# A change to a kernel

A Trainium2 kernel in Tile. Each change is traced through the code before it is run; then its result is given, and at the end why.

## The inputs

From the reference program:

~~~python
kernel_name = 'mk_gnn_ffn_d2_gnn_r8_2027c5'
~~~

The reference program's inputs, by name, type and shape:

~~~text
x: float32 [1250, 512]
src: int32 [41250]
dst: int32 [41250]
L0_gnn_wc: float32 [512, 512]
L0_gnn_wn: float32 [512, 512]
L0_gnn_bias: float32 [512]
L0_ffn_ln_g: float32 [512]
L0_ffn_ln_b: float32 [512]
L0_ffn_Wq: float32 [512, 512]
L0_ffn_Wk: float32 [512, 512]
L0_ffn_Wv: float32 [512, 512]
L0_ffn_Wo: float32 [512, 512]
L0_ffn_qn_g: float32 [64]
L0_ffn_kn_g: float32 [64]
L0_ffn_gate_W: float32 [512, 8]
L0_ffn_gate_b: float32 [8]
L0_ffn_W1: float32 [8, 512, 256]
L0_ffn_b1: float32 [8, 256]
L0_ffn_W2: float32 [8, 256, 512]
L0_ffn_b2: float32 [8, 512]
L1_gnn_W_self: float32 [512, 512]
L1_gnn_W_neigh: float32 [512, 512]
L1_gnn_bias: float32 [512]
L1_gnn_gamma: float32 [512]
L1_gnn_beta: float32 [512]
L1_ffn_pos_w: float32 [512, 1, 3]
L1_ffn_pos_b: float32 [512]
L1_ffn_qkv_w: float32 [1536, 512]
L1_ffn_qkv_b: float32 [1536]
L1_ffn_wo_w: float32 [512, 512]
L1_ffn_wo_b: float32 [512]
~~~

## The kernel

This version passes the check below. Parts that the changes do not touch are left out, as marked.

~~~python
from contextlib import ExitStack
import concourse.bass as bass
import concourse.tile as tile
from concourse import bass_isa, mybir
from concourse._compat import with_exitstack
from concourse.bass import ds
from concourse.masks import make_identity
F32 = mybir.dt.float32
F16 = mybir.dt.float16
BF16 = mybir.dt.bfloat16
F32R = mybir.dt.float32r
U16 = mybir.dt.uint16
# ... lines 13 to 16 left out
N = 1250
P = 125
T = N // P
D = 512
K = D // 128
H = 8
DH = D // H
# ... lines 24 to 28 left out
G = NCK // GC
# ... lines 30 to 33 left out
BANK = 50
# ... lines 35 to 38 left out
LOWEST = -3.0e38
@with_exitstack
def tile_general(ctx: ExitStack, tc: tile.TileContext, a: dict, out: bass.AP):
    nc = tc.nc
    PSUM = bass.MemoryType.PSUM
# ... lines 44 to 46 left out
    work = ctx.enter_context(tc.tile_pool(name="work", bufs=2))
# ... lines 48 to 73 left out
    with (
        tc.tile_pool(name="edges", bufs=1) as ix,
        tc.tile_pool(name="onehot", bufs=4) as oh,
        tc.tile_pool(name="ps_adj", bufs=2, space=PSUM) as ps_adj,
    ):
# ... lines 79 to 113 left out
        nc.gpsimd.affine_select(
            out=causal, in_=causal, compare_op=ALU.is_ge, fill=LOWEST, base=0,
# ... lines 116 to 137 left out
        below = ix.tile([G, T], F32, name="below")
        nc.vector.tensor_scalar(live, low, d_max, None, op0=ALU.is_le)
        nc.vector.tensor_scalar(below, low, float(P), d_min, op0=ALU.add, op1=ALU.is_gt)
        nc.vector.tensor_mul(live, live, below)
        g_rest = ix.tile([G, 1], F32, name="g_rest")
        nc.vector.tensor_scalar(g_rest, g_end, -1.0, float(NCK + GC), op0=ALU.mult, op1=ALU.add)
        marks = ix.tile([G, 2, T], F32, name="marks")
        nc.vector.tensor_scalar(marks[:, 0, :], live, g_rest, None, op0=ALU.mult)
        nc.vector.tensor_scalar(marks[:, 1, :], live, g_end, None, op0=ALU.mult)
# ... lines 147 to 149 left out
        nc.vector.tensor_scalar(first, tops[0:1, 0, :], -1.0, float(NCK), op0=ALU.mult, op1=ALU.add)
# ... lines 151 to 155 left out
        for m in range(T):
# ... lines 157 to 174 left out
            for j, (t0, t1) in enumerate(CHUNKS):
                n = (t1 - t0) * P
                nc.tensor.matmul(acc[j][:, :n], zero[:, :P], zero[:, :n], start=False, stop=True)
                nc.scalar.copy(AT[:, m, span(t0, t1)], acc[j][:, :n])
# ... lines 179 to 188 left out
    def norm(dest, x):
# ... lines 190 to 194 left out
        nc.vector.tensor_scalar(rs, mv[:, 1:2], EPS, None, op0=ALU.add)
        nc.vector.reciprocal(rs, rs)
        nc.scalar.sqrt(rs, rs)
        nc.vector.tensor_scalar(dest, x, mv[:, 0:1], rs, op0=ALU.subtract, op1=ALU.mult)
# ... lines 199 to 206 left out
    with tc.tile_pool(name="g0", bufs=1) as g0:
        hT = g0.tile([128, K, N], F32, name="hT")
        nb = g0.tile([P, T, D], F32, name="nb")
        for t in range(T):
# ... lines 211 to 213 left out
            nc.scalar.copy(hT[:, :, span(t, t + 1)], transposed(h))
            ps = ps_mm()
            product(ps[:P], hT, t, w_n)
            nc.scalar.copy(nb[:, t, :], ps[:P])
        for t in range(T):
# ... lines 219 to 230 left out
            nc.vector.scalar_tensor_tensor(X[:, t, :], agg[:P], rc, u, op0=ALU.mult, op1=ALU.add)
    atf_pool.__exit__(None, None, None)
    def attention_out(o, sums, t):
        r = work.tile([P, H], F32, name="r")
        nc.vector.reciprocal(r, sums)
        o_sb = work.tile([P, H, DH], F32, tag="heads", name="o_sb")
        nc.vector.tensor_mul(o_sb, o[:P].rearrange("p (h d) -> p h d", h=H),
                             r[:, :, None].to_broadcast([P, H, DH]))
        oT = work.tile([128, K, P], F32, tag="xT4", name="oT")
        nc.scalar.copy(oT, transposed(o_sb.rearrange("p h d -> p (h d)")))
        return oT
    def weighted_values(o, h, probs, V, n_tiles, ap):
        pT = ap.tile([P, T, P], F32, name="pT")
        for t0 in range(0, n_tiles, 4):
# ... lines 245 to 248 left out
            nc.scalar.copy(pT[:, t0:t1, :], ps[:P, : (t1 - t0) * P].rearrange("p (t n) -> p t n", n=P))
        for t in range(n_tiles):
            nc.tensor.matmul(o[:P, h * DH : (h + 1) * DH], pT[:, t, :], V[:, t, h * DH : (h + 1) * DH],
                             start=(t == 0), stop=(t == n_tiles - 1))
    def attend(scores, values, finish):
        steps = [(i, h) for i in range(T) for h in range(H)]
        made = {steps[0]: scores(*steps[0])}
        for n, (i, h) in enumerate(steps):
            if n + 1 < len(steps):
                made[steps[n + 1]] = scores(*steps[n + 1])
            values(i, h, made.pop((i, h)))
# ... lines 260 to 266 left out
    with tc.tile_pool(name="qkv0", bufs=1) as qkv0:
# ... lines 268 to 270 left out
        for t in range(T):
# ... lines 272 to 277 left out
            for k in range(K):
                nc.scalar.activation(hT[:, k, :], ps[:, k, :], AF.Identity,
                                     bias=ln_b[:, k : k + 1], scale=ln_g[:, k : k + 1])
            for w, g, dest in ((w_q, qn_g, qT), (w_k, kn_g, kT)):
# ... lines 282 to 286 left out
                nc.vector.tensor_reduce(ss, sq.rearrange("p (h d) -> p h d", h=H), AX.X, ALU.add)
                nc.vector.tensor_scalar(ss, ss, 1e-12, None, op0=ALU.add)
                nc.vector.reciprocal(ss, ss)
                nc.scalar.sqrt(ss, ss)
                xn = work.tile([P, H, DH], F32, tag="heads", name="xn")
                nc.vector.tensor_mul(xn, ps[:P].rearrange("p (h d) -> p h d", h=H),
                                     ss[:, :, None].to_broadcast([P, H, DH]))
                nc.vector.tensor_scalar(dest[:, :, span(t, t + 1)], transposed(xn.rearrange("p h d -> p (h d)")),
                                        g, 1.0 if dest is qT else float(DH) ** 0.5, op0=ALU.mult, op1=ALU.mult)
            ps = ps_mm()
            product(ps[:P], hT, 0, w_v)
            nc.scalar.copy(V[:, t, :], ps[:P])
        w_o = load_w(a["Wo"], "w_o")
        experts = {0: load_expert(0), 1: load_expert(1)}
        with tc.tile_pool(name="att0", bufs=2) as at0:
            row_state = {}
            def scores0(i, h):
                if h == 0:
                    sums = work.tile([P, H], F32, name="sums")
                    row_state[i] = (ps_o(), sums)
                sums = row_state[i][1]
                j, b = h // 2, h % 2 * DH
                n = (i + 1) * P
                s = at0.tile([P, N], F32, name="s")
                for t0 in range(0, i + 1, 4):
                    t1 = min(t0 + 4, i + 1)
                    ps = ps_mm()
                    nc.tensor.matmul(ps[:P, : (t1 - t0) * P], qT[b : b + DH, j, span(i, i + 1)],
                                     kT[b : b + DH, j, span(t0, t1)], start=True, stop=True)
                    if t1 == i + 1:
                        if t1 - 1 > t0:
                            nc.scalar.copy(s[:, span(t0, i)], ps[:P, : (i - t0) * P])
                        nc.vector.tensor_add(s[:, span(i, i + 1)], ps[:P, span(i - t0, i - t0 + 1)], causal)
                    else:
                        nc.scalar.copy(s[:, span(t0, t1)], ps[:P, : (t1 - t0) * P])
                nm = at0.tile([P, 1], F32, name="nm")
                nc.vector.tensor_reduce(nm, s[:, :n], AX.X, ALU.max, negate=True)
                nc.scalar.activation(s[:, :n], s[:, :n], AF.Exp, bias=nm, accum_out=sums[:, h : h + 1])
# ... lines 325 to 327 left out
            def finish0(i):
                oT = attention_out(*row_state.pop(i), i)
# ... lines 330 to 336 left out
    with tc.tile_pool(name="moe", bufs=2) as moe:
        gate = moe.tile([P, T, E], F32, name="gate", bufs=1)
        for t in range(T):
# ... lines 340 to 345 left out
            nm = moe.tile([P, 1], F32, name="nm")
            nc.vector.tensor_reduce(nm, g, AX.X, ALU.max, negate=True)
            total = moe.tile([P, 1], F32, name="total")
            nc.scalar.activation(g, g, AF.Exp, bias=nm, accum_out=total)
            nc.vector.reciprocal(total, total)
            nc.vector.tensor_scalar(gate[:, t, :], g, total, None, op0=ALU.mult)
# ... lines 352 to 358 left out
        for e in range(E):
            if e + 2 < E:
                experts[e + 2] = load_expert(e + 2)
            elif e + 2 == E:
# ... lines 363 to 365 left out
            w1, w2 = experts.pop(e)
            hid = moe.tile([128, FF // 128, N], F32, name="hid")
            for f in range(FF // 128):
                for t0, t1 in CHUNKS:
# ... lines 370 to 375 left out
                    nc.scalar.activation(hid[:, f, span(t0, t1)], ps[:, :n], AF.Gelu_apprx_tanh,
                                         bias=b1[:, c : c + 1])
            for t in range(T):
# ... lines 379 to 382 left out
                nc.vector.scalar_tensor_tensor(X[:, t, :], ps[:P], gate[:, t, e : e + 1], X[:, t, :],
                                               op0=ALU.mult, op1=ALU.add)
    y_pool.__exit__(None, None, None)
    with tc.tile_pool(name="g1", bufs=1) as g1, tc.tile_pool(name="adj", bufs=2) as adj:
# ... lines 387 to 389 left out
        for t in range(T):
            h = work.tile([P, D], F32, name="h")
            norm(h, X[:, t, :])
            nc.scalar.copy(hT[:, :, span(t, t + 1)], transposed(h))
            ps = ps_mm()
            product(ps[:P], hT, t, w_m)
            nc.scalar.copy(nb[:, t, :], ps[:P])
        for t in range(T):
            at = adj.tile([P, N], F32, name="at")
            nc.gpsimd.tensor_copy(at, ATu[:, t, :])
            deg = work.tile([P, 1], F32, name="rc")
            nc.vector.tensor_reduce(deg, at, AX.X, ALU.add)
# ... lines 402 to 404 left out
            for t0, t1 in CHUNKS:
# ... lines 406 to 408 left out
                nc.scalar.copy(ad[:, t0:t1, :], ps[:P, : (t1 - t0) * P].rearrange("p (t n) -> p t n", n=P))
# ... lines 410 to 416 left out
            nc.vector.scalar_tensor_tensor(u, agg[:P], deg, u, op0=ALU.mult, op1=ALU.add)
# ... lines 418 to 424 left out
    with tc.tile_pool(name="qkv1", bufs=1) as qkv1:
# ... lines 426 to 428 left out
        with tc.tile_pool(name="conv", bufs=1) as conv:
# ... lines 430 to 433 left out
            for t in range(T):
# ... lines 435 to 437 left out
                nc.scalar.copy(hT[:, :, 1 + t * P : 1 + (t + 1) * P], transposed(h))
            for k in range(K):
                c = xT[:, k, :]
                nc.vector.tensor_scalar(c, hT[:, k, 1 : N + 1], pos_w[:, k, 1:2], pos_b[:, k : k + 1],
                                        op0=ALU.mult, op1=ALU.add)
                nc.vector.scalar_tensor_tensor(c, hT[:, k, 0:N], pos_w[:, k, 0:1], c, op0=ALU.mult, op1=ALU.add)
                nc.vector.scalar_tensor_tensor(c, hT[:, k, 2 : N + 2], pos_w[:, k, 2:3], c,
                                               op0=ALU.mult, op1=ALU.add)
                nc.gpsimd.tensor_add(c, c, hT[:, k, 1 : N + 1])
            for w, dest, c0, by in ((w_q, qT, 0, float(D) ** -0.5), (w_k, kT, K, 1.0)):
                for f in range(K):
                    for t0, t1 in CHUNKS:
# ... lines 450 to 454 left out
                        nc.vector.tensor_scalar(dest[:, f, span(t0, t1)], ps[:, :n], qk_b[:, c0 + f : c0 + f + 1],
                                                by, op0=ALU.add, op1=ALU.mult)
# ... lines 457 to 461 left out
        with tc.tile_pool(name="att1", bufs=2) as at1:
            row_state = {}
            def scores1(i, h):
                if h == 0:
                    sums = work.tile([P, H], F32, name="sums")
                    row_state[i] = (ps_o(), sums)
                sums = row_state[i][1]
                j, b = h // 2, h % 2 * DH
                s = at1.tile([P, N], F32, name="s1")
                for t0, t1 in CHUNKS:
                    ps = ps_mm()
                    nc.tensor.matmul(ps[:P, : (t1 - t0) * P], qT[b : b + DH, j, span(i, i + 1)],
                                     kT[b : b + DH, j, span(t0, t1)], start=True, stop=True)
                    nc.scalar.copy(s[:, span(t0, t1)], ps[:P, : (t1 - t0) * P])
                best = at1.tile([P, TOPK], F32, name="best")
                rest = at1.tile([P, N], F32, name="rest")
                nc.vector.max(out=best[:, 0:8], in_=s)
                nc.vector.match_replace(out=rest, in_to_replace=best[:, 0:8], in_values=s, imm_value=LOWEST)
                nc.vector.max(out=best[:, 8:16], in_=rest)
                nc.vector.match_replace(out=rest, in_to_replace=best[:, 8:16], in_values=rest, imm_value=LOWEST)
                nm = at1.tile([P, 1], F32, name="nm1")
                nc.vector.tensor_scalar(nm, best[:, 0:1], -1.0, None, op0=ALU.mult)
                nc.scalar.activation(s, s, AF.Exp, bias=nm)
                nc.vector.scalar_tensor_tensor(s, rest, LOWEST, s, op0=ALU.is_equal, op1=ALU.mult,
                                               accum_out=sums[:, h : h + 1])
                return s
            def values1(i, h, probs):
                weighted_values(row_state[i][0], h, probs, V, T, at1)
            def finish1(i):
                oT = attention_out(*row_state.pop(i), i)
                ps = ps_sm()
                for k in range(K):
                    nc.tensor.matmul(ps[:P], oT[:, k, :], w_o[:, k, :], start=(k == 0), stop=(k == K - 1))
                nc.vector.tensor_add(X[:, i, :], X[:, i, :], ps[:P])
                nc.sync.dma_start(out[span(i, i + 1), :], X[:, i, :])
            attend(scores1, values1, finish1)
# ... lines 498 to 504 left out
def tile_usual(ctx: ExitStack, tc: tile.TileContext, a: dict, out: bass.AP):
    nc = tc.nc
    PSUM = bass.MemoryType.PSUM
    def pool(name, bufs, side="right"):
# ... lines 509 to 517 left out
    EVEN, ODD = slice(0, DH), slice(DH, 128)
# ... lines 519 to 545 left out
    def stats(pool, x):
# ... lines 547 to 551 left out
        nc.vector.tensor_scalar(rs, mv[:, 1:2], EPS, None, op0=ALU.add)
# ... lines 553 to 555 left out
    def normed(dest, x, mv, rs):
        nc.vector.tensor_scalar(dest, x, mv[:, 0:1], rs, op0=ALU.subtract, op1=ALU.mult)
    def norm(dest, x):
        normed(dest, x, *stats(work, x))
    def split(hi, lo, ps):
        nc.scalar.copy(hi, ps)
# ... lines 562 to 604 left out
    nc.gpsimd.affine_select(
        out=causal, in_=causal, compare_op=ALU.is_ge, fill=LOWEST, base=0,
# ... lines 607 to 621 left out
    nc.vector.tensor_scalar(tile_s, src_f, -(P - 1) / 2.0, 1.0 / P, op0=ALU.add, op1=ALU.mult)
    nc.vector.tensor_scalar(tile_s, tile_s, MAGIC, MAGIC, op0=ALU.add, op1=ALU.subtract)
    for i in range(2):
        nc.vector.scalar_tensor_tensor(key[:, :, i], loc, float(T), tile_s, op0=ALU.mult, op1=ALU.add)
        nc.vector.scalar_tensor_tensor(loc_s[:, :, i], tile_s, -float(P), src_f, op0=ALU.mult, op1=ALU.add)
# ... lines 627 to 631 left out
    with (
        tc.tile_pool(name="ps_adj", bufs=4, space=PSUM) as ps_adj,
        tc.tile_pool(name="ps_g0", bufs=3, space=PSUM) as ps_g0,
    ):
# ... lines 636 to 646 left out
        def clear_banks(r):
            for b in sorted({b for q in range(ROUND) for b in touched.get(r * ROUND + q, ())} - opened):
                opened.add(b)
                banks[b] = ps_adj.tile([128, BANK * T], F32, name="bank")
                nc.scalar.copy(banks[b], zero)
        def counts(r, L, R):
            for q in range(ROUND):
                c = r * ROUND + q
                w0 = first_dst(c)
                for b in touched[c]:
                    d0, d1 = max(w0, b * BANK), min(w0 + WIN, (b + 1) * BANK)
                    nc.tensor.matmul(banks[b][:, (d0 - b * BANK) * T : (d1 - b * BANK) * T], L[:, q, :],
                                     R[:, q, (d0 - w0) * T : (d1 - w0) * T], start=False, stop=(c == final[b]),
                                     skip_group_check=True)
        def keep_counts(r):
            for b in sorted(banks):
                if final[b] < (r + 1) * ROUND:
                    got = banks.pop(b)[:P].rearrange("p (d s) -> p s d", s=T)
                    nc.scalar.copy(CT[:, :, b * BANK : (b + 1) * BANK], got)
# ... lines 666 to 668 left out
        def node_norm(t):
            mv, rs = hs[t]
            hs[t] = g0t.tile([P, D], F32, name="h0", bufs=2)
            nc.vector.tensor_scalar(hs[t], X[:, t, :], mv[:, 0:1], rs, op0=ALU.subtract, op1=ALU.mult)
        def node_turn(t):
            ps = ps_g0.tile([128, 512], F32, tag="tp", name="ps_tp0", bufs=1)
            h = hs.pop(t)
# ... lines 676 to 678 left out
            nc.scalar.copy(hTs[t], ps[:, : K * P].rearrange("p (k n) -> p k n", k=K))
# ... lines 680 to 697 left out
        final = {b: max(c for c in touched if b in touched[c]) for b in range(N // BANK)}
# ... lines 699 to 702 left out
        for r in range(rounds):
            if r + 2 < rounds:
                made[r + 2] = one_hots(r + 2)
            while late:
                late.pop(0)()
            clear_banks(r + 1)
            counts(r, *made.pop(r))
            keep_counts(r)
            while order and (order[0][0] <= r or r == rounds - 1):
                _, i, t = order.pop(0)
                steps0[i](t)
        while late:
            late.pop(0)()
# ... lines 716 to 740 left out
    stacks_pool, stacks_p = pool("stacks", 3)
# ... lines 742 to 745 left out
    def adj_turn(t):
# ... lines 747 to 749 left out
        for h in range(2):
# ... lines 751 to 753 left out
            nc.scalar.copy(ads[t][:, 5 * h : 5 * h + 5, :],
# ... lines 755 to 758 left out
    def adj_sum(t):
        nc.gpsimd.tensor_add(X[:, t, :], X[:, t, :], bias0)
        rc = cnts.pop(t)
# ... lines 762 to 764 left out
        ad = ads.pop(t)
        nc.vector.tensor_reduce(part, ad.bitcast(F32), AX.X, ALU.add)
# ... lines 767 to 769 left out
        nc.vector.scalar_tensor_tensor(X[:, t, :], agg[:P], rc, X[:, t, :], op0=ALU.mult, op1=ALU.add)
# ... lines 771 to 777 left out
    def turn0(t):
# ... lines 779 to 781 left out
        ps = transposed(hs.pop(t))
        for k in range(K):
            nc.scalar.activation(hT[:, k, :], ps[:, k, :], AF.Identity,
                                 bias=ln_b[:, k : k + 1], scale=ln_g[:, k : k + 1])
# ... lines 786 to 796 left out
    K2 = qkv0.tile([128, H, N], F32R, name="K2")
    V = qkv0.tile([P, T, D], F32, name="V")
    kn_gs = const.tile([128, 1], F32, name="kn_gs")
    nc.vector.tensor_scalar(kn_gs, kn_g, float(DH) ** 0.5, None, op0=ALU.mult)
    def project0(t, w):
# ... lines 802 to 806 left out
        nc.vector.tensor_reduce(ss, sq.rearrange("p (h d) -> p h d", h=H), AX.X, ALU.add)
        nc.vector.tensor_scalar(ss, ss, 1e-12, None, op0=ALU.add)
# ... lines 809 to 811 left out
    def scaled0(ps, ss):
        xn = work.tile([P, H, DH], F32, tag="heads", name="xn")
        nc.vector.tensor_mul(xn, ps[:P].rearrange("p (h d) -> p h d", h=H),
                             ss[:, :, None].to_broadcast([P, H, DH]))
        return xn
    def keep_q0(t, xn):
        nc.vector.tensor_scalar(qT[:, :, span(t, t + 1)], transposed(xn.rearrange("p h d -> p (h d)")),
                                qn_g, None, op0=ALU.mult)
    def keep_k0(t, xn):
        ps = transposed(xn.rearrange("p h d -> p (h d)"))
        for a_, (own, other) in enumerate(PAIRS):
            hi, lo = (K2[r, a_::2, span(t, t + 1)] for r in (own, other))
            nc.scalar.activation(hi, ps[own], AF.Copy, scale=kn_gs[own])
            nc.vector.scalar_tensor_tensor(lo, ps[own], kn_gs[own], hi.bitcast(F32),
                                           op0=ALU.mult, op1=ALU.subtract)
    steps = [(i, j) for i in (8, 9, 7, 6, 5, 4, 3, 2, 1, 0) for j in range(K)]
    stacks, score, es, pTs, outs, oTs, sums, rest = {}, {}, {}, {}, {}, {}, {}, []
    def on(n):
        return 0 <= n < len(steps)
    def halves0(n):
        if not on(n):
            return
        i, j = steps[n]
        S = stacks[n] = stacks_p.tile([128, 2, 2, P], F32R, name="stacks")
        for a_, (own, other) in enumerate(PAIRS):
            hi, lo = S[own, 0, a_, :], S[own, 1, a_, :]
            q = qT[own, j, span(i, i + 1)]
            nc.scalar.copy(hi, q)
            nc.gpsimd.tensor_sub(lo, q, hi.bitcast(F32))
            nc.sync.dma_start(S[other, 1, a_, :].bitcast(F32), hi.bitcast(F32))
            nc.sync.dma_start(S[other, 0, a_, :].bitcast(F32), lo.bitcast(F32))
    for t in range(T):
# ... lines 844 to 848 left out
        nc.scalar.copy(V[:, t, :], ps[:P])
# ... lines 850 to 857 left out
        hTs.pop(t)
    nc.vector.tensor_reduce(edges, deg, AX.X, ALU.add)
# ... lines 860 to 864 left out
    with (
        tc.tile_pool(name="att0", bufs=2, side="right", reuse_waits="tile") as at0,
        tc.tile_pool(name="ps_s0", bufs=1, space=PSUM, reuse_waits="tile") as ps_s0,
        tc.tile_pool(name="ps_t0", bufs=1, space=PSUM, reuse_waits="tile") as ps_t0,
        tc.tile_pool(name="ps_o0", bufs=1, space=PSUM, reuse_waits="tile") as ps_o0,
    ):
        def scores0(n, a_):
            if not on(n):
                return
            i, j = steps[n]
            ps = score[n, a_] = ps_s0.tile([P, 3 * 512], F32, tag=f"S{a_}", name="S")
            end = (i + 1) * P
            for n0 in range(0, end, 512):
                n1 = min(n0 + 512, end)
                for x in range(2):
                    w = n0 + (n1 - n0 + 1) // 2 * 2
                    nc.tensor.matmul(ps[:, n0:w], stacks[n][:, x, a_, :], K2[:, 2 * j + a_, n0:w],
                                     start=(x == 0), stop=(x == 1))
                    d0 = max(n0, i * P)
                    if x == 0 and d0 < n1:
                        nc.tensor.matmul(ps[:, d0:n1], ident_b[:P, :P], causal[:, d0 - i * P : n1 - i * P],
                                         start=False, stop=False, skip_group_check=True)
        def largest0(n, a_):
            if not on(n):
                return
            s = score[n, a_][:, : (steps[n][0] + 1) * P]
            nm = at0.tile([P, 1], F32, tag=f"nm{a_}", name="nm")
            nc.vector.tensor_reduce(nm, s, AX.X, ALU.max, negate=True)
            score[n, a_] = (s, nm)
        def weights0(n, a_):
            if not on(n):
                return
            if a_ == 0:
                sums[n] = at0.tile([P, 2], F32, name="sums0")
            s, nm = score.pop((n, a_))
            e = es[n, a_] = at0.tile([P, N], F32, tag=f"e{a_}", name="e")
            nc.scalar.activation(e[:, : (steps[n][0] + 1) * P], s, AF.Exp, bias=nm, accum_out=sums[n][:, a_ : a_ + 1])
        def sums_over0(n):
            if not on(n):
                return
            nc.vector.reciprocal(sums[n], sums[n])
            rb = at0.tile([P, 2, DH], F32, name="rb0")
            nc.gpsimd.tensor_copy(rb, sums[n][:, :, None].to_broadcast([P, 2, DH]))
            sums[n] = rb.rearrange("p h d -> p (h d)")
        def turns0(n):
            if not on(n):
                return []
            i, j = steps[n]
            pT = pTs[n] = at0.tile([P, 2, T, P], F32, name="pT")
            def turn(m, a_, t0, t1):
                ps = ps_t0.tile([128, 512], F32, tag="t", name="ps_t0")
                for t in range(t0, t1):
                    nc.tensor.transpose(ps[:P, span(t - t0, t - t0 + 1)], es[n, a_][:, span(t, t + 1)], ident[:P, :P])
# ... lines 918 to 920 left out
                else:
                    nc.scalar.copy(dest, got)
            blocks = [(a_, t0) for a_ in range(2) for t0 in range(0, i + 1, 4)]
            return [lambda m=m, a_=a_, t0=t0: turn(m, a_, t0, min(t0 + 4, i + 1)) for m, (a_, t0) in enumerate(blocks)]
        def values0(n, part):
            if not on(n):
                return
            i, j = steps[n]
            if part == 0:
                outs[n] = ps_o0.tile([128, 512], F32, tag="o", name="O")
                nc.tensor.transpose(outs[n][:, 256 : 256 + P], sums.pop(n), ident[:P, :P])
            for t in range((i + 1) * part // 3, (i + 1) * (part + 1) // 3):
                for a_ in range(2):
                    h = 2 * j + a_
                    nc.tensor.matmul(outs[n][a_ * DH : (a_ + 1) * DH, :P], V[:, t, h * DH : (h + 1) * DH],
                                     pTs[n][:, a_, t, :], start=(t == 0), stop=(t == i))
        def scale0(n):
            if not on(n):
                return
            i, j = steps[n]
            if j == 0:
                oTs[i] = at0.tile([128, K, P], F32, name="oT0")
            R = at0.tile([128, P], F32, name="R0")
            nc.scalar.copy(R, outs[n][:, 256 : 256 + P])
            nc.vector.tensor_mul(oTs[i][:, j, :], outs.pop(n)[:, :P], R)
            if j == K - 1:
                rest.extend((i, f) for f in range(K))
        def project0():
            if rest:
                i, f = rest.pop(0)
                ps = ps_o0.tile([128, 512], F32, tag="o", name="O")
                for k in range(K):
                    nc.tensor.matmul(ps[:, :P], w_o[:, k, f * 128 : (f + 1) * 128], oTs[i][:, k, :],
                                     start=(k == 0), stop=(k == K - 1))
                quarter[0] = (i, f, ps)
        def finish0():
            if quarter[0] is not None:
# ... lines 958 to 962 left out
        for a_ in range(2):
            scores0(0, a_)
        for n in range(len(steps) + 2):
            finish0()
            turns = turns0(n - 1)
            def turn(last=False):
                for f in turns if last else turns[:1]:
                    f()
                del turns[: len(turns) if last else 1]
# ... lines 972 to 991 left out
            turn(last=True)
# ... lines 993 to 996 left out
        while rest or quarter[0]:
# ... lines 998 to 1003 left out
    with tc.tile_pool(name="moe", bufs=2) as moe:
        gate = moe.tile([P, T, E], F32, name="gate", bufs=1)
        for t in range(T):
# ... lines 1007 to 1012 left out
            nm = moe.tile([P, 1], F32, name="nm")
            nc.vector.tensor_reduce(nm, g, AX.X, ALU.max, negate=True)
            total = moe.tile([P, 1], F32, name="total")
            nc.scalar.activation(g, g, AF.Exp, bias=nm, accum_out=total)
            nc.vector.reciprocal(total, total)
            nc.vector.tensor_scalar(gate[:, t, :], g, total, None, op0=ALU.mult)
# ... lines 1019 to 1025 left out
        for e in range(E):
            if e + 2 < E:
                experts[e + 2] = load_expert(e + 2)
            elif e + 2 == E:
# ... lines 1030 to 1032 left out
            w1, w2 = experts.pop(e)
            hid = moe.tile([128, FF // 128, N], F32, name="hid")
            for f in range(FF // 128):
                for t0, t1 in CHUNKS:
# ... lines 1037 to 1042 left out
                    nc.scalar.activation(hid[:, f, span(t0, t1)], ps[:, :n], AF.Gelu_apprx_tanh,
                                         bias=b1[:, c : c + 1])
            for t in range(T):
# ... lines 1046 to 1049 left out
                nc.vector.scalar_tensor_tensor(X[:, t, :], ps[:P], gate[:, t, e : e + 1], X[:, t, :],
                                               op0=ALU.mult, op1=ALU.add)
# ... lines 1052 to 1068 left out
    for t in range(T):
# ... lines 1070 to 1073 left out
        nc.scalar.copy(xT, transposed(h))
# ... lines 1075 to 1086 left out
    def cast1(t):
        if t < T:
            ads[t] = adj.tile([P, T, P], F32R, name="ad1")
            nc.scalar.copy(ads[t], CT[:, :, span(t, t + 1)])
    def adj_sum1(t):
        agg = ps_o()
        summed(agg[:P], ads.pop(t))
        u = work.tile([P, D], F32, name="u")
        nc.vector.scalar_tensor_tensor(u, agg[:P], deg[:, t : t + 1], slot[:P, t, :], op0=ALU.mult, op1=ALU.add)
        mv, rs = stats(work, u)
        us[t] = (u, mv, rs)
    def scale1_(t):
        if not 0 <= t < T:
            return
        u, mv, rs = us.pop(t)
        nm = work.tile([P, 1], F32, name="nm1_")
        nc.vector.scalar_tensor_tensor(nm, mv[:, 0:1], -1.0, rs, op0=ALU.mult, op1=ALU.mult)
        nc.scalar.activation(u, u, AF.Identity, bias=nm, scale=rs)
# ... lines 1105 to 1114 left out
    def turn1_(t):
# ... lines 1116 to 1118 left out
        nc.scalar.copy(hT[:, t, :, 1 : P + 1], transposed(hs.pop(t)))
# ... lines 1120 to 1126 left out
    def conv1(t0, t1):
        for k in range(K):
            c = xT[:, k, span(t0, t1)].rearrange("p (t n) -> p t n", n=P)
            at = hT[:, t0:t1, k, :]
            nc.scalar.activation(c, at[:, :, 1 : P + 1], AF.Identity, bias=pos_b[:, k : k + 1], scale=pos_m[:, k : k + 1])
            nc.vector.scalar_tensor_tensor(c, at[:, :, :P], pos_w[:, k, 0:1], c, op0=ALU.mult, op1=ALU.add)
            nc.vector.scalar_tensor_tensor(c, at[:, :, 2:], pos_w[:, k, 2:3], c, op0=ALU.mult, op1=ALU.add)
    pos_m = const.tile([128, K], F32, name="pos_m")
    nc.vector.tensor_scalar(pos_m, pos_w[:, :, 1], 1.0, None, op0=ALU.add)
    cast1(0)
    for t in range(T + 3):
        cast1(t + 1)
        if t < T:
            adj_sum1(t)
        stats1(t - 2)
        scale1_(t)
        normed1(t - 2)
        turn1_(t - 3)
        if t - 3 == 2:
            conv1(0, 2)
    close(work_pool, adj_pool, g1_pool, atu_pool)
    qkv1_pool, qkv1 = pool("qkv1", 1, "left")
    qT = qkv1.tile([128, K, N], F32, name="qT1")
    K2 = qkv1.tile([128, H, N], F32R, name="K2")
    V = qkv1.tile([P, T, D], F32, name="V1")
    def project1_(t0, t1):
        n = (t1 - t0) * P
        for w in (w_q, w_k):
            for f in range(K):
                ps = ps_mm()
                for k in range(K):
                    nc.tensor.matmul(ps[:, :n], w[:, k, f * 128 : (f + 1) * 128], xT[:, k, span(t0, t1)],
                                     start=(k == 0), stop=(k == K - 1))
                if w is w_q:
                    nc.vector.tensor_scalar(qT[:, f, span(t0, t1)], ps[:, :n], qk_b[:, f : f + 1],
                                            float(D) ** -0.5, op0=ALU.add, op1=ALU.mult)
                    continue
                for i, (own, other) in enumerate(PAIRS):
                    hi, lo = (K2[r, 2 * f + i, span(t0, t1)] for r in (own, other))
                    b = qk_b[own, K + f : K + f + 1]
                    nc.scalar.activation(hi, ps[own, :n], AF.Identity, bias=b)
                    nc.vector.scalar_tensor_tensor(lo, ps[own, :n], b, hi.bitcast(F32),
                                                   op0=ALU.add, op1=ALU.subtract)
    def values1_(t0, t1):
        for t in range(t0, t1):
            ps = ps_mm()
            product(ps[:P], xT, t, w_v)
            nc.vector.tensor_add(V[:, t, :], ps[:P], v_b)
    conv1(2, 6)
    project1_(0, 2)
    values1_(0, 2)
    conv1(6, 10)
    project1_(2, 6)
    values1_(2, 6)
    project1_(6, 10)
    values1_(6, 10)
    manual.__exit__(None, None, None)
    close(xc_pool, slots_pool, rows1_pool, wpool_pool, rows_pool)
    psum_pool.__exit__(None, None, None)
    TINY = 2.0 ** -22
    wo_pool, wo_p = pool("wo", 1)
    w_o = wo_p.tile([128, K, D], F32, name="w_o1")
    nc.sync.dma_start(w_o, a["wo"].rearrange("(k p) f -> p k f", p=128))
    GROUPS = ((0, 4), (4, 8), (8, 12), (12, 16), (16, 20))
    bad = const.tile([1, 1], I32, name="bad")
    with (
        tc.tile_pool(name="att1", bufs=2, side="right", reuse_waits="tile") as at1,
        tc.tile_pool(name="ps_s1", bufs=1, space=PSUM) as ps_s1,
        tc.tile_pool(name="ps_t1", bufs=1, space=PSUM) as ps_t1,
        tc.tile_pool(name="ps_o1", bufs=1, space=PSUM) as ps_o1,
    ):
# ... lines 1198 to 1207 stand in the diff
            if a_ == 0:
                stacks[i] = at1.tile([128, 2, H, P], F32R, name="stacks")
            S = stacks[i]
            own, other = PAIRS[a_]
            hi, lo = S[own, 0, a_::2, :], S[own, 1, a_::2, :]
            q = qT[own, :, span(i, i + 1)]
            nc.scalar.copy(hi, q)
# ... lines 1215 to 1268 stand in the diff
        def turn1(n, g):
            if not 0 <= n <= last:
                return
            if g == 0:
                pTs[n] = at1.tile([P, 2 * T, P], F32, name="pT1")
            turned[n, g] = ps_t1.tile([128, 512], F32, tag="t", name="ps_t1")
            g0, g1 = GROUPS[g]
            for b in range(g0, g1):
                nc.tensor.transpose(turned[n, g][:P, span(b - g0, b - g0 + 1)],
                                    es[n, b // T][:, span(b % T, b % T + 1)], ident[:P, :P])
        def keep1(n, g):
            if not 0 <= n <= last:
                return
            g0, g1 = GROUPS[g]
            nc.scalar.activation(pTs[n][:, g0:g1, :],
                                 turned.pop((n, g))[:P, : (g1 - g0) * P].rearrange("p (t n) -> p t n", n=P),
                                 AF.Relu)
        def sums1(i):
            d = sums[i] = at1.tile([P, H, TOPK], F32, name="d_best", bufs=1)
            best = bests.pop(i)
            nc.gpsimd.tensor_sub(d, best, best[:, :, 0:1].to_broadcast([P, H, TOPK]))
        def sums_exp1(i):
            nc.scalar.activation(sums[i], sums[i], AF.Exp)
        def sums_over1(i):
# ... lines 1293 to 1298 stand in the diff
        def sums_turn1(i):
            turned[i] = ps_t1.tile([128, 512], F32, tag="t", name="ps_t1")
            rb = sums.pop(i)
            for k in range(K):
                nc.tensor.transpose(turned[i][:, span(k, k + 1)], rb[:, k * 128 : (k + 1) * 128], ident[:P, :P])
        def sums_keep1(i):
            R = sums[i] = at1.tile([128, K, P], F32, name="R1", bufs=1)
            nc.scalar.copy(R, turned.pop(i)[:, : K * P].rearrange("p (k n) -> p k n", k=K))
        def scale1(i):
            nc.gpsimd.tensor_mul(oTs[i], oTs[i], sums.pop(i))
        def values1(n, t0, t1):
# ... lines 1310 to 1320 stand in the diff
            if not 0 <= n <= last:
# ... lines 1322 to 1331 stand in the diff
            projected.append((i, cols, y))
        def finish1():
            while projected:
                i, cols, y = projected.pop(0)
                if cols.start == 0:
                    ys[i] = at1.tile([P, D], F32, name="y1")
                nc.vector.tensor_add(ys[i][:, cols], X[:, i, cols], y)
                if cols.stop == D:
                    nc.sync.dma_start(out[span(i, i + 1), :], ys.pop(i))
        stacks, sums, oTs, ys, projected = {}, {}, {}, {}, []
# ... lines 1342 to 1391 stand in the diff
        nc.vector.tensor_reduce(worst[:, 0:1], signs, AX.X, ALU.add)
        nc.vector.tensor_copy(worst[:, 1:2], edges)
        nc.gpsimd.partition_all_reduce(worst, worst, P, bass_isa.ReduceOp.add)
        missing = at1.tile([1, 1], F32, name="missing", bufs=1)
        nc.vector.tensor_scalar(missing, worst[0:1, 1:2], -1.0, float(NE), op0=ALU.mult, op1=ALU.add)
        nc.vector.tensor_tensor(missing, missing, worst[0:1, 0:1], ALU.max)
        nc.vector.tensor_scalar(bad, missing, 0.5, None, op0=ALU.is_gt)
    anew = nc.values_load(bad[0:1, 0:1], min_val=0, max_val=1)
    close(wo_pool, qkv1_pool, keep_pool, const_pool)
    return anew
def kernel(**inputs):
    import numpy as np
    import concourse.bacc as bacc
    from concourse.bass_utils import run_bass_kernel_spmd
    v = {k: np.asarray(x) for k, x in inputs.items()}
    def columns(x):
        return x.reshape(-1, 128).T
    src, dst = v["src"], v["dst"]
    arrays = {
        "x": v["x"],
        "src_c": src.reshape(NCK, P).T,
        "dst_c": dst.reshape(NCK, P).T,
        "dst_g": dst.reshape(G, GC * P),
        "wc": v["L0_gnn_wc"],
        "wn": v["L0_gnn_wn"],
        "bias0": v["L0_gnn_bias"],
        "ln_g": columns(v["L0_ffn_ln_g"]),
        "ln_b": columns(v["L0_ffn_ln_b"]),
        "Wq": v["L0_ffn_Wq"],
        "Wk": v["L0_ffn_Wk"],
        "Wv": v["L0_ffn_Wv"],
        "Wo": v["L0_ffn_Wo"],
        "qn_g": np.tile(v["L0_ffn_qn_g"], 2).reshape(128, 1),
        "kn_g": np.tile(v["L0_ffn_kn_g"], 2).reshape(128, 1),
        "gate_W": v["L0_ffn_gate_W"].reshape(K, 128, E).transpose(1, 0, 2),
        "gate_b": v["L0_ffn_gate_b"],
        "W1": v["L0_ffn_W1"],
        "b1": columns(v["L0_ffn_b1"]),
        "W2": v["L0_ffn_W2"],
        "b2": v["L0_ffn_b2"],
        "W_self": v["L1_gnn_W_self"].T,
        "W_neigh": v["L1_gnn_W_neigh"].T,
        "bias1": v["L1_gnn_bias"],
        "gamma": v["L1_gnn_gamma"],
        "beta": v["L1_gnn_beta"],
        "pos_w": v["L1_ffn_pos_w"].reshape(K, 128, 3).transpose(1, 0, 2),
        "pos_b": columns(v["L1_ffn_pos_b"]),
        "qkv": v["L1_ffn_qkv_w"].T,
        "qk_b": columns(v["L1_ffn_qkv_b"][: 2 * D]),
        "v_b": v["L1_ffn_qkv_b"][2 * D :],
        "wo": v["L1_ffn_wo_w"].T,
        "wo_b": v["L1_ffn_wo_b"],
    }
    nc = bacc.Bacc("TRN2", target_bir_lowering=False, num_devices=1)
    feed, args = {}, {}
    for name, x in arrays.items():
        x = np.ascontiguousarray(x)
        feed[f"in_{name}"] = x
        args[name] = nc.dram_tensor(f"in_{name}", x.shape, mybir.dt.from_np(x.dtype), kind="ExternalInput").ap()
    out = nc.dram_tensor("out", (N, D), F32, kind="ExternalOutput").ap()
# ... lines 1452 to 1455 left out
~~~

## The check

Each version is built for the chip and then run in the instruction-level simulator with its race detector on. The run must end, and the outputs must be finite and agree with the reference within bounds. A version can fail by a data race, a semaphore race, a deadlock, NaN or inf, wrong values, a read of memory that it has not written, or a refusal by the build. The simulator fills memory that was never written with NaN and refuses most reads of bytes that still belong to an earlier tile. Tile gives a tile its slot at its first write; tiles of one tag take their slots in the order in which the code first writes them, while other ready work may be reordered; a deadlock over slots is found when the kernel is built.

## Change 1, to the kernel above

~~~diff
--- before.py
+++ after.py
@@ -1198,10 +1198,7 @@
         signs = at1.tile([P, T * H], F32, name="signs", bufs=1)
         steps = [(i, j) for i in range(T) for j in range(K)]
         last = len(steps) - 1
-        S2 = ps_s1.tile([P, 6 * 512], F32, name="S2")
-        O = ps_o1.tile([128, 512], F32, name="O")
-        CUTS = ((0, 512, 1024, N), (0, 512, 1024, N))
-        found, bests, es, pTs, turned = {}, {}, {}, {}, {}
+        score, found, bests, es, pTs, outs, turned = {}, {}, {}, {}, {}, {}, {}
         def halves1(i, a_):
             if i >= T:
                 return
@@ -1215,54 +1212,60 @@
             nc.gpsimd.tensor_sub(lo, q, hi.bitcast(F32))
             nc.sync.dma_start(S[other, 1, a_::2, :].bitcast(F32), hi.bitcast(F32))
             nc.sync.dma_start(S[other, 0, a_::2, :].bitcast(F32), lo.bitcast(F32))
-        def score(a_, n0=0, n1=N):
-            return S2[:, a_ * 1536 + n0 : a_ * 1536 + n1]
-        def scores1(n, a_):
+        def scores1(n, a_, *chunks):
             if n > last:
                 return
             i, j = steps[n]
             h = 2 * j + a_
-            for n0, n1 in zip(CUTS[a_][:-1], CUTS[a_][1:]):
+            if (n, a_) not in score:
+                score[n, a_] = ps_s1.tile([P, 3 * 512], F32, tag=f"S{a_}", name="S")
+            for c in chunks:
+                n0, n1 = c * 512, min(c * 512 + 512, N)
                 for x in range(2):
-                    nc.tensor.matmul(score(a_, n0, n1), stacks[i][:, x, h, :], K2[:, h, n0:n1],
+                    nc.tensor.matmul(score[n, a_][:, n0:n1], stacks[i][:, x, h, :], K2[:, h, n0:n1],
                                      start=(x == 0), stop=(x == 1))
-        def search1(n, a_, *between):
+        def first1(n, a_):
             if n > last:
-                for f in between:
-                    f()
                 return
             i, j = steps[n]
             h = 2 * j + a_
             if h == 0:
                 bests[i] = at1.tile([P, H, TOPK], F32, name="best")
-            s = score(a_)
             top = bests[i][:, h, :]
-            rest = at1.tile([P, N], F32, name="rest", bufs=1)
             nm = at1.tile([P, 1], F32, tag=f"nm{a_}", name="nm1")
             gap = at1.tile([P, 1], F32, tag=f"gap{a_}", name="gap")
-            below = at1.tile([P, 1], F32, tag=f"below{a_}", name="below")
-            nc.vector.max(out=top[:, 0:8], in_=s)
+            nc.vector.max(out=top[:, 0:8], in_=score[n, a_][:, :N])
             nc.gpsimd.tensor_scalar(nm, top[:, 0:1], -1.0, None, op0=ALU.mult)
             nc.gpsimd.tensor_scalar(gap, top[:, 7:8], -1.0, top[:, 0:1], op0=ALU.mult, op1=ALU.max)
             nc.gpsimd.tensor_scalar(gap, gap, TINY, None, op0=ALU.mult)
-            nc.vector.match_replace(out=rest, in_to_replace=top[:, 0:8], in_values=s, imm_value=LOWEST)
-            for f in between:
-                f()
+            found[n, a_] = (nm, gap, top)
+        def without1(n, a_):
+            if n > last:
+                return
+            nm, gap, top = found[n, a_]
+            rest = at1.tile([P, N], F32, name="rest", bufs=1)
+            nc.vector.match_replace(out=rest, in_to_replace=top[:, 0:8], in_values=score[n, a_][:, :N],
+                                    imm_value=LOWEST)
+            found[n, a_] = (nm, gap, top, rest)
+        def second1(n, a_):
+            if n > last:
+                return
+            nm, gap, top, rest = found[n, a_]
+            below = at1.tile([P, 1], F32, tag=f"below{a_}", name="below")
             nc.vector.max(out=top[:, 8:16], in_=rest)
-            nc.vector.tensor_scalar(below, top[:, 15:16], -1.0, gap, op0=ALU.mult, op1=ALU.add)
-            found[n, a_] = (nm, below)
+            nc.gpsimd.tensor_scalar(below, top[:, 15:16], -1.0, gap, op0=ALU.mult, op1=ALU.add)
+            found[n, a_] = below
         def weights1(n, a_):
             if n > last:
                 return
             e = at1.tile([P, N], F32, tag=f"e{a_}", name="e")
-            nc.scalar.activation(e, score(a_), AF.Exp, bias=found[n, a_][0])
+            nc.scalar.activation(e, score[n, a_][:, :N], AF.Exp, bias=found[n, a_][0])
             es[n, a_] = e
         def select1(n, a_):
             if not 0 <= n <= last:
                 return
-            below = found.pop((n, a_))[1]
             sg = at1.tile([P, N], F16, tag=f"sg{a_}", name="sg", bufs=1)
-            nc.scalar.activation(sg, score(a_), AF.Sign, bias=below,
+            nc.scalar.activation(sg, score.pop((n, a_))[:, :N], AF.Sign, bias=found.pop((n, a_)),
                                  accum_out=signs[:, 2 * n + a_ : 2 * n + a_ + 1])
             e = es[n, a_]
             nc.gpsimd.tensor_mul(e, e, sg)
@@ -1293,6 +1296,9 @@
             r = at1.tile([P, H], F32, name="r1", bufs=1)
             nc.vector.tensor_reduce(r, sums[i], AX.X, ALU.add)
             nc.vector.reciprocal(r, r)
+            sums[i] = r
+        def sums_wide1(i):
+            r = sums[i]
             rb = at1.tile([P, H, DH], F32, name="rb1", bufs=1)
             nc.gpsimd.tensor_copy(rb, r[:, :, None].to_broadcast([P, H, DH]))
             sums[i] = rb.rearrange("p h d -> p (h d)")
@@ -1310,11 +1316,13 @@
             if not 0 <= n <= last:
                 return
             i, j = steps[n]
+            if t0 == 0:
+                outs[n] = ps_o1.tile([128, 512], F32, tag="o", name="O")
             pT = pTs[n]
             for t in range(t0, t1):
                 for a_ in range(2):
                     h = 2 * j + a_
-                    nc.tensor.matmul(O[a_ * DH : (a_ + 1) * DH, :P],
+                    nc.tensor.matmul(outs[n][a_ * DH : (a_ + 1) * DH, :P],
                                      V[:, t, h * DH : (h + 1) * DH], pT[:, a_ * T + t, :],
                                      start=(t == 0), stop=(t == T - 1))
         def outputs1(n):
@@ -1322,10 +1330,10 @@
                 return
             i, j = steps[n]
             if j == 0:
-                oTs[i] = at1.tile([128, K, P], F32, name="oT1")
-            nc.scalar.copy(oTs[i][:, j, :], O[:, :P])
-        def project1(i, c, width=D // K, y=None):
-            y = O[:P, 256 : 256 + width] if y is None else y
+                oTs[i] = at1.tile([128, K, P], F32, name="oT1", bufs=3)
+            nc.scalar.copy(oTs[i][:, j, :], outs.pop(n)[:, :P])
+        def project1(i, c, width=D // K):
+            y = ps_o1.tile([128, 512], F32, tag="o", name="O")[:P, :width]
             cols = slice(c * width, (c + 1) * width)
             for k in range(K):
                 nc.tensor.matmul(y, oTs[i][:, k, :], w_o[:, k, cols], start=(k == 0), stop=(k == K - 1))
@@ -1342,50 +1350,62 @@
         with tc.manual_schedule():
             for a_ in range(2):
                 halves1(0, a_)
-            scores1(0, 0)
+            scores1(0, 0, 2, 0, 1)
             for n in range(len(steps) + 3):
-                i, c = (n - K) // K, n % K
-                ended = 0 <= i < T
+                i, c = n // K - 1, n % K
+                i = i if i < T else None
+                final = i == T - 1
+                if i is not None and i >= 0 and c == 1 and not final:
+                    sums_over1(i)
+                first1(n, 0)
+                values1(n - 2, 0, 5)
                 select1(n - 1, 1)
-                search1(n, 0, finish1)
-                if ended and c == 0:
-                    sums1(i)
                 turn1(n - 1, 0)
+                values1(n - 2, 5, 8)
                 keep1(n - 1, 0)
+                without1(n, 0)
+                scores1(n, 1, 2, 1, 0)
+                if n <= last and c < 2:
+                    halves1(steps[n][0] + 1, c)
+                weights1(n, 0)
                 turn1(n - 1, 1)
-                values1(n - 2, 0, T // 2)
-                weights1(n, 0)
+                values1(n - 2, 8, T)
                 keep1(n - 1, 1)
-                scores1(n, 1)
-                values1(n - 2, T // 2, T)
-                if ended and c == 0:
+                second1(n, 0)
+                outputs1(n - 2)
+                if i is not None and i >= 0:
+                    if c == 0:
+                        sums1(i)
+                    if c == 1 and not final:
+                        sums_wide1(i)
+                    if c == (1 if final else 2):
+                        sums_turn1(i)
+                        sums_keep1(i)
+                    if c == (1 if final else 3):
+                        scale1(i)
+                first1(n, 1)
+                select1(n, 0)
+                turn1(n - 1, 2)
+                if final:
+                    project1(*((i - 1, c, D // 2) if c < 2 else (i, 0, D)))
+                elif i is not None and i >= 1:
+                    project1(i - 1, c)
+                scores1(n + 1, 0, 2)
+                keep1(n - 1, 2)
+                if i is not None and i >= 0 and c == 0:
                     sums_exp1(i)
-                    sums_over1(i)
-                outputs1(n - 2)
-                select1(n, 0)
-                search1(n, 1)
-                if ended and c == 1:
-                    sums_turn1(i)
-                    sums_keep1(i)
-                    scale1(i)
-                turn1(n - 1, 2)
-                keep1(n - 1, 2)
+                    if final:
+                        sums_over1(i)
+                        sums_wide1(i)
+                without1(n, 1)
                 turn1(n - 1, 3)
-                if c >= 2 and ended:
-                    if i < T - 1:
-                        project1(i, c - 2)
-                    elif c == 2:
-                        project1(i, 0, D, ps_t1.tile([128, 512], F32, tag="t", name="ps_t1")[:P])
-                elif c < 2 and 0 <= i - 1:
-                    project1(i - 1, c + 2)
-                scores1(n + 1, 0)
+                keep1(n - 1, 3)
+                scores1(n + 1, 0, 0, 1)
                 weights1(n, 1)
-                keep1(n - 1, 3)
                 turn1(n - 1, 4)
                 keep1(n - 1, 4)
-                if n <= last and steps[n][1] >= 2:
-                    halves1(steps[n][0] + 1, steps[n][1] - 2)
-            finish1()
+                second1(n, 1)
+                finish1()
         nc.vector.tensor_scalar(signs, signs, float(N - 2 * TOPK), None, op0=ALU.add)
         nc.vector.tensor_mul(signs, signs, signs)
         worst = at1.tile([P, 2], F32, name="worst", bufs=1)
~~~

### Trace

1. The diff, hunk by hunk.
- Hunk 1: tile `S2` (six banks), tile `O` and `CUTS` go. `score` becomes a dict, and `outs` is new.
- Hunk 2: `scores1` takes chunk numbers and makes `[P, 3*512]` tiles under tags `S0`/`S1`. `search1` splits into `first1`, `without1`, `second1`. `below` moves to GpSimd. `found` changes shape at each stage. `weights1` and `select1` read `score[n, a_]`.
- Hunk 3: `sums_over1` splits, with `sums_wide1` taking the broadcast.
- Hunks 4 and 5: the output accumulator becomes a tile per step, tag `o`. `oT1` gets bufs=3. `project1` takes its own `o` tile.
- Hunk 6: the manual order is rewritten.

2. PSUM space. `S0` and `S1` take 3 x 2 KiB banks each, so six. Tag `t` takes one and tag `o` one. The total is 8 banks of 8, which the Trainium skill's PSUM page gives as the size. `ps_s1`, `ps_t1` and `ps_o1` are all bufs=1, and no other tag is used in them in the printed code. It fits exactly.

3. Name capture. `score`, `outs`, `final` and `rest` also exist earlier in `tile_usual`. Does rebinding break a closure? Users such as `scores0`, `counts` and `keep_counts` have all run by then. `rest` is local in `without1` and `second1`. The loop's `final` boolean is rebound after the dict's last use. No live closure sees a wrong object.

4. Shape of `found`. After `first1` it is `(nm, gap, top)`, after `without1` `(nm, gap, top, rest)`, after `second1` the tile `below`. `weights1(n,0)` reads `found[n, a_][0]`; it stands after `without1(n,0)` and before `second1(n,0)`, so it gets `nm`. `weights1(n,1)` stands between `without1(n,1)` and `second1(n,1)`: also `nm`. `select1(n,0)` follows `second1(n,0)`, and `select1(n-1,1)` runs in the next trip after `second1(n-1,1)`. Both pop `below`. Each stage matches.

5. Score tiles. Chunks are 0:512, 512:1024 and 1024:1250, each inside one bank, each with its own start at x == 0. The trip-0 tile gets 2, 0, 1 before the loop; `scores1(n,1,2,1,0)` covers all three; `scores1(n+1,0,2)` and `scores1(n+1,0,0,1)` cover the rest. All 1250 columns are written before `first1` reads `[:, :N]`. Widths 512 and 226 are even, as the removed cuts were.

6. Slot reuse of `S0`: does the new first write come before an old read? The tile for n+1 is first written in `scores1(n+1,0,2)`. Readers of n are `first1`, `without1`, `weights1` and `select1(n,0)`; the last stands just before `turn1(n-1,2)`, ahead of that write. For `S1`, `scores1(n,1,...)` follows `select1(n-1,1)`. VectorE and ScalarE both read S0 in `without1(n,0)` and `weights1(n,0)`; the accesses lie in one tile, and tracked same-bank accesses by two engines are serialized. The same holds for S1 in `without1(n,1)` and `weights1(n,1)`; the overlaps between the two tiles, for example `first1(n,0)` on S0 beside `select1(n-1,1)` on S1, are in separate banks. The PSUM page's collision needs the same bank and quadrant, so this is closed.

7. `rest` has one slot. The order is `without1(n,0)`, `second1(n,0)`, `without1(n,1)`, `second1(n,1)`, then the next trip. Each write follows the preceding read. For `sg`, each tile is multiplied into `e` in the same `select1` call, before the next first write.

8. GpSimd `below`: `nc.gpsimd.tensor_scalar(below, top[:, 15:16], -1.0, gap, ...)`. The operands `top`, `gap` and `below` are SBUF tiles, so the ban on PSUM for GpSimd does not apply. The form equals the `gap` line with a pointer scalar. The value is gap - top15, as before.

9. Tag `o`, one slot. In trip n, `values1(n-2,0,5)` makes the tile, the 5:8 and 8:10 parts follow, `outputs1(n-2)` reads it and then `project1` makes the next tile. `finish1` at the trip's end reads `y`, and the next trip's `values1` comes after. `outs` is made at t0 == 0 and popped in `outputs1`. The two `a_` groups lie in partitions 0-63 and 64-127, separate quadrants, so a start in one leaves the other's bits alone, as the PSUM page measures. All 128 partitions by 125 columns are written before `outputs1` copies them.

10. Tag `t`, one slot. The sequence is turn 0, keep 0, turn 1, keep 1, optionally sums_turn and sums_keep, then turn 2, keep 2, turn 3, keep 3, turn 4, keep 4. Each keep precedes the next turn. Turn 2 reads b = 8..11, thus `es[n-1,1]`, already masked by `select1(n-1,1)`. No slot wait points forward.

11. Row chain. T = 10, K = 4, 40 steps, trips 0..42.
- For row i with c = n % 4 in trips 4(i+1)..4(i+1)+3: sums1 and exp at c = 0, over and wide at c = 1, turn and keep at c = 2, scale at c = 3. `bests[i]` is complete after `second1(4i+3,1)`.
- The oT quarters of row i are written at trips 4i+2..4i+5, and scale runs at 4i+7. For row 0 that is 2..5, then 7.
- Projection of row i-1 runs in trips 4(i+1)+c, after its scale: row 0 at 8..11, row 7 at 36..39.
- Last block: trip 40 (c = 0) does sums1, exp, over and wide for row 9 and projects row 8, columns 0:256. At trip 41, `outputs1(39)` completes oT of row 9, then turn, keep and scale; row 8's columns 256:512 are projected. At trip 42 row 9 is projected with width 512, and `finish1` ends that trip.
Row 8 was scaled at trip 39. Every row and column is stored.

12. `oT1` slots: row i lives from trip 4i+2 to at most 4i+11, and row i+3 first writes at 4i+14. Three slots suffice. `d_best`, `r1`, `rb1` and `R1` are single: `sums1(i+1)` follows `sums_over1(i)`, wide for i+1 follows the turn of i, and `sums_keep1(9)` at trip 41 follows `scale1(8)` at 39.

13. `halves1` now runs at c = 0 and 1. `stacks[i+1]` is first written at trip 4i; its slot held `stacks[i-1]`, last read by `scores1(4i-1,1)` in trip 4i-1. First read is `scores1(4i+4,0,2)` in trip 4i+3. Trip 36 asks for row 10 and returns. Both halves and both DMAs stand before the reads.

14. Cycles across in-order queues: PE's `scores1(n+1,0,2)` waits on ScalarE's `select1(n,0)`, which waits on GpSimd `below`, which waits on VectorE's second max. All stand earlier in the manual order, and for the slots that steps 6 to 13 follow, the last access before each release stands earlier too. No cycle appears.

15. SBUF growth is one `oT1` slot, 2000 bytes. The visible total is about 82 KB for `at1`, 80 KB for `qkv1`, 20 KB for X if it is still held, and 8 KB for `w_o`, about 192 KB against some 213 KB; the const contents are left out, so the sum cannot be closed.

16. Forecast: no printed line gives a fault. The riskiest access is the reuse of the single `o` slot between accumulation and projection; `outputs1(n - 2)` before `project1` and `finish1()` at the trip's end close it. What remains is the unseen SBUF total. A pass is expected.

Verdict before the run: it passes the check (chance of passing: 88 in 100).

### Result

The version passed the check. It also gave the right result on a Trainium2 chip.

## Why change 1 passed

A near version produced NaN or inf:

~~~text
output 0 (1250, 512): relative error nan (under 2e-2 is asked for); farthest at (1000, 0): nan for 269.1142272949219; 64000 of 640000 elements are not finite
~~~

From that version to this one:

~~~diff
--- before.py
+++ after.py
@@ -1387,8 +1387,8 @@
                 select1(n, 0)
                 turn1(n - 1, 2)
-                if i is not None and i >= 1:
+                if final:
+                    project1(*((i - 1, c, D // 2) if c < 2 else (i, 0, D)))
+                elif i is not None and i >= 1:
                     project1(i - 1, c)
-                if final and c == 2:
-                    project1(i, 0, D)
                 scores1(n + 1, 0, 2)
                 keep1(n - 1, 2)
~~~

The change could most easily have broken at the tail of the new schedule, where row 8 must be projected before the loop ends. `for n in range(len(steps) + 3)` runs n = 0 to 42. With `i, c = n // K - 1, n % K`, row index i = 9 has only three trips, c = 0, 1, 2, at n = 40, 41, 42.

The line that keeps this right is `project1(*((i - 1, c, D // 2) if c < 2 else (i, 0, D)))`. Row 8 goes out in two halves of 256 columns at n = 40 and 41, and row 9 whole at n = 42.

The near version called `project1(i - 1, c)` with the default width of 128, so row 8 got columns 0:128, 128:256 and 256:384. Its last quarter needed c = 3, at n = 43, which the loop never reaches. `finish1` stores a row only under `if cols.stop == D:`, so the row 8 `dma_start` was never issued.

The message fits exactly. The farthest element is (1000, 0), and row 8 begins at 8 x 125 = 1000. The count 64000 is 125 x 512, the whole row block. The NaN is the simulator's fill of memory never written. The deciding rule comes from the code.

The trace in hindsight. Step 11 decided the point that the near version exposes: it gives row 8 columns 0:256 at trip 40 and 256:512 at trip 41, row 9 at trip 42, and concludes that every row and column is stored. Step 12 recounts correctly: row i lives to trip 4i+11 and row i+3 first writes at 4i+14; with two slots row i+2 would write at 4i+10.

Step 10 is false in "b = 8..11, thus es[n-1,1]". With `es[n, b // T]` and T = 10, b = 8 and 9 read `es[n-1, 0]`; only 10 and 11 read `es[n-1, 1]`. Both are masked by then, so the order holds.

Step 15 rested on left-out const contents; the result shows that SBUF fits.

To carry over. When a pipelined loop's work is moved to other trips, count the trips that the last rows really get, and check that the piece which triggers the store falls inside them.
